# A change to a kernel

A Trainium2 kernel in Tile for eight cores. Each change is traced through the code before it is run; then its result is given, and at the end why.

## The inputs

From the reference program:

~~~python
kernel_name = 'mk_xattn_ffn_d1_seqx_r8_371e19'
~~~

The reference program's inputs, by name, type and shape, before any split over the cores:

~~~text
x: bfloat16 [32, 64, 128]
ctx_1024: bfloat16 [32, 64, 128]
L0_xattn_Wq: bfloat16 [128, 128]
L0_xattn_bq: bfloat16 [128]
L0_xattn_Wk: bfloat16 [128, 128]
L0_xattn_bk: bfloat16 [128]
L0_xattn_Wv: bfloat16 [128, 128]
L0_xattn_bv: bfloat16 [128]
L0_ffn_gate_w: bfloat16 [128, 8]
L0_ffn_gate_b: bfloat16 [8]
L0_ffn_w1: bfloat16 [8, 128, 1024]
L0_ffn_b1: bfloat16 [8, 1024]
L0_ffn_w2: bfloat16 [8, 512, 128]
L0_ffn_b2: bfloat16 [8, 128]
~~~

## The kernel

This version passes the check below.

~~~python
import numpy as np
import ml_dtypes
import concourse.bass as bass
from concourse import mybir
F32 = mybir.dt.float32
BF = mybir.dt.bfloat16
FR = mybir.dt.float32r
ALU = mybir.AluOpType
ACTF = mybir.ActivationFunctionType
S = 64
D = 128
E = 8
def input_shard_spec():
    return {
        "x": (("core_a", "core_b", "hbm"), None, None),
        "ctx_1024": (("core_a", "core_b", "hbm"), None, None),
    }
def _consts():
    s = np.arange(S)
    lam = s / S
    alpha = float(np.clip(1.0 * (1.0 + 0.5 * (1.5 - 2.0) / 2.0), 0.1, 3.0))
    beta = 2 * 1 + 1 - 2 * 1.5
    wave = 1.0 + 0.1 * np.sin(alpha * lam) * np.cos(-2.0 * lam + beta * lam**2)
    sg = lambda z: 1.0 / (1.0 + np.exp(-z))
    gate = lambda z: 0.9 * 0.5 + 0.1 * sg(z)
    msc = 0.4 * gate(0.7) + 0.3 * gate(0.8) + 0.3 * gate(0.6)
    kidx = s.astype(np.float32) + np.float32(1e-10)
    filt = np.exp(1j * 1.5 * np.arctan(np.log(kidx.astype(np.float64))))
    f3 = filt**3
    f3 = (f3 + np.conj(f3[(-s) % S])) / 2
    th = 2 * np.pi * np.outer(s, s) / S
    tr, ti = np.cos(th), -np.sin(th)
    g = f3[:, None] * np.exp(1j * th) / S
    def blk(a):
        z = np.zeros((2 * S, 2 * S))
        z[:S, :S] = a
        z[S:, S:] = a
        return z
    t = np.concatenate([blk(tr), blk(ti)], 1)
    t_hi = t.astype(ml_dtypes.bfloat16)
    t_lo = (t - t_hi.astype(np.float64)).astype(ml_dtypes.bfloat16)
    gm = np.stack([blk(g.real), blk(g.imag), -blk(g.imag)], 1)
    eye = np.eye(32)
    z = np.zeros((32, 32))
    W, X, Y, Z = [np.concatenate([eye if i == j else z for j in range(4)], 0) for i in range(4)]
    a_re, a_im = (W, -X), (X, W)
    b_re, b_im = (Y, Z), (-Z, Y)
    ap_re, ap_im = (W, X), (-X, W)
    nb_re, nb_im = (-Y, Z), (-Z, -Y)
    left = [a_re, a_im, b_re, b_im, nb_re, nb_im, ap_re, ap_im]
    sl = np.concatenate([np.concatenate([c[0] for c in left], 1), np.concatenate([c[1] for c in left], 1)], 1)
    amat = np.eye(128)
    amat[127, :] = -1.0
    amat[127, 127] = 0.0
    sel8 = np.zeros((8, 8, 128))
    for e in range(8):
        sel8[e, e] = 1.0
    wv = np.tile(wave, 2)[:, None]
    bf = lambda a: np.ascontiguousarray(a).astype(ml_dtypes.bfloat16)
    return dict(
        ca=np.concatenate([t_hi, t_lo], 1),
        cb=np.concatenate([bf(sl), bf(amat)], 1),
        cf=np.concatenate([gm.reshape(128, 384), np.eye(128)], 1).astype(np.float32),
        wv=wv.astype(np.float32),
        sel8=bf(sel8), msc=float(msc),
    )
def kernel(tc, ins, outs):
    nc = tc.nc
    C = _consts()
    msc = C["msc"]
    NU = 5
    x_d, c_d, out_d = ins["x"], ins["ctx_1024"], outs[0]
    with tc.sbuf_pool(name="sb", bufs=1) as sb, tc.tile_pool(name="wk", bufs=3) as wk, \
            tc.psum_pool(name="ps", bufs=1) as ps:
        def bank(shape, name, dt=F32):
            return ps.tile(shape, dt, name=name, tag="bank", bufs=4)
        def wbank(shape, name, dt=F32):
            return ps.tile(shape, dt, name=name, tag="wp", bufs=3)
        def const(name, shape, dt, eng):
            h = nc.inline_tensor(np.ascontiguousarray(C[name]), name="cst_" + name)
            t = sb.tile(shape, dt, name=name)
            eng.dma_start(out=t[:], in_=h.ap() if hasattr(h, "ap") else h[:])
            return t
        xs = sb.tile([128, 2, D], BF, name="xs")
        cs = sb.tile([128, 2, D], BF, name="cs")
        nc.sync.dma_start(out=xs[:], in_=x_d[:, :, :].rearrange("(t b) s d -> (b s) t d", t=2))
        nc.scalar.dma_start(out=cs[:], in_=c_d[:, :, :].rearrange("(t b) s d -> (b s) t d", t=2))
        warm = sb.tile([128, 512], BF, name="warm")
        tiny = sb.tile([128, 1], F32, name="tiny")
        ca = const("ca", [128, 512], BF, nc.sync)
        wqkv = sb.tile([128, 3, D], BF, name="wqkv")
        bqkv = sb.tile([128, 3], BF, name="bqkv")
        nc.sync.dma_start(out=wqkv[:, 0, :], in_=ins["L0_xattn_Wk"][:, :])
        cb = const("cb", [128, 640], BF, nc.sync)
        nc.sync.dma_start(out=wqkv[:, 1, :], in_=ins["L0_xattn_Wv"][:, :])
        nc.sync.dma_start(out=wqkv[:, 2, :], in_=ins["L0_xattn_Wq"][:, :])
        wave = const("wv", [128, 1], F32, nc.sync)
        t2 = [ca[:, 0:256], ca[:, 256:512]]
        selm, amat = cb[:, 0:512], cb[:, 512:640]
        gm = sb.tile([128, 384], FR, name="gm")
        gmr, gmi, gmn = gm[:, 0:128], gm[:, 128:256], gm[:, 256:384]
        w1 = sb.tile([128, E, 1024], BF, name="w1")
        w1p = sb.tile([128, E, 1024], BF, name="w1p")
        w2 = sb.tile([128, E, 4, D], BF, name="w2")
        gwb = sb.tile([128, E], BF, name="gwb")
        gbb = sb.tile([1, E], BF, name="gbb")
        b2b = sb.tile([E, D], BF, name="b2b")
        def load_w1(e, n):
            nc.sync.dma_start(out=w1[:, e:e + n, :], in_=ins["L0_ffn_w1"][e:e + n, :, :].rearrange("e d f -> d e f"))
        def load_w2(e, n):
            nc.sync.dma_start(out=w2[:, e:e + n, :, :], in_=ins["L0_ffn_w2"][e:e + n, :, :].rearrange("e (p c) d -> p e c d", c=4))
        load_w1(0, 1)
        nc.sync.dma_start(out=gwb[:], in_=ins["L0_ffn_gate_w"][:, :])
        nc.sync.dma_start(out=gbb[:], in_=ins["L0_ffn_gate_b"][:].rearrange("(o e) -> o e", o=1))
        load_w1(1, 1)
        cf = const("cf", [128, 512], F32, nc.sync)
        eyef = cf[:, 384:512]
        nc.sync.dma_start(out=w1p[127:128, :, :], in_=ins["L0_ffn_b1"][:, :].rearrange("(o e) f -> o e f", o=1))
        for e in (2, 4, 6):
            load_w1(e, 2)
        sel8 = const("sel8", [8, 8, 128], BF, nc.sync)
        nc.sync.dma_start(out=b2b[:], in_=ins["L0_ffn_b2"][:, :])
        load_w2(0, 4)
        load_w2(4, 4)
        half = sb.tile([128, 2], F32, name="half")
        mhalf = sb.tile([128, 2], F32, name="mhalf")
        last = sb.tile([1, 128], BF, name="last")
        bl = sb.tile([128, 3, 128], BF, name="bl")
        ytb = sb.tile([128, 2, 128], BF, name="ytb")
        ytf = sb.tile([128, 2, 128], F32, name="ytf")
        st1 = sb.tile([128, 2, 6], F32, name="st1")
        mv1 = sb.tile([128, 2, 2], F32, name="mv1")
        nrm = sb.tile([128, 2], F32, name="nrm")
        r1 = sb.tile([128, 2], F32, name="r1")
        sv = sb.tile([128, 2], F32, name="sv")
        aw = sb.tile([128, 2], F32, name="aw")
        xq = sb.tile([128, 2, D], FR, name="xq")
        t32 = sb.tile([128, 256], FR, name="t32")
        uc = sb.tile([128, 2, 256], FR, name="uc")
        ux = sb.tile([128, 2, 256], FR, name="ux")
        wkv = sb.tile([128, 2, 384], FR, name="wkv")
        wq = sb.tile([128, 2, 256], FR, name="wq")
        x2 = sb.tile([128, 2, D], F32, name="x2")
        st2 = sb.tile([128, 2, 6], F32, name="st2")
        mv2 = sb.tile([128, 2, 2], F32, name="mv2")
        r2 = sb.tile([128, 2], F32, name="r2")
        y = sb.tile([128, 2, D], F32, name="y")
        gwf = sb.tile([128, E], F32, name="gwf")
        mx = sb.tile([128, 2, 8], F32, name="mx")
        dl = sb.tile([128, 2], F32, name="dl")
        thd = sb.tile([128, 2], F32, name="thd")
        hs = sb.tile([128, 2, E], F32, name="hs")
        e1 = sb.tile([128, 2, E], F32, name="e1")
        G = sb.tile([128, 2, E], F32, name="G")
        gtb = sb.tile([8, 2, 128], BF, name="gtb")
        gB = sb.tile([128, E, 128], BF, name="gB")
        yG = sb.tile([128, E, 128], BF, name="yG")
        acc = sb.tile([128, 2, D], F32, name="acc")
        lg = sb.tile([128, 2, E], F32, name="lg")
        ga = sb.tile([128, 2, E], F32, name="ga")
        gb = sb.tile([128, 2, E], F32, name="gb")
        kv = [sb.tile([128, 384], F32, name="kv%d" % t) for t in range(2)]
        mine = [sb.tile([128, D], BF, name="mine%d" % t) for t in range(2)]
        every = [sb.tile([128, 8, D], BF, name="every%d" % t) for t in range(2)]
        ov = out_d[:, :, :].rearrange("(r t b) s d -> (b s) t r d", r=8, t=2)
        pbig = ps.tile([128, 512], F32, name="pbig")
        pos = pbig[:, 0:128]
        V, A, P, T = nc.vector, nc.scalar, nc.gpsimd, nc.tensor
        def heat(n, cols=512):
            for _ in range(n):
                T.matmul(pbig[:, 0:cols], warm[:, 0:128], warm[:, 0:cols], start=True, stop=True)
        def stats(src, t, st, mv):
            V.bn_stats(out=st[:, t, :], in_=src[:, t, :])
            V.bn_aggr(out=mv[:, t, :], in_=st[:, t, :])
        folds = {}
        def fold(e, j):
            p = wbank([128, 512], "pfw")
            T.matmul(p[:], amat, w1[:, e, 512 * j:512 * j + 512], start=True, stop=True)
            folds[e, j] = p
        def fev(e, j, copy=None):
            p = folds[e, j]
            (copy or A.copy)(out=w1p[0:127, e, 512 * j:512 * j + 512], in_=p[0:127, :])
        tm = {}
        def prod(left, right, nm, ri, eng=None):
            if ri == 0:
                tm[nm] = (wk.tile([128, 2, 2, 128], F32, name="pr" + nm, tag="pr"),
                          wk.tile([128, 2, 2, 2, 32], F32, name="sm" + nm, tag="sm"),
                          wk.tile([128, 2, 2, 32], FR if nm[0] == "d" else F32, name="res" + nm, tag="res" + nm[0]))
            (eng or V).tensor_tensor(
                out=tm[nm][0][:, ri].rearrange("p a (j c) -> p a j c", c=32),
                in0=left.rearrange("p (a j c) -> p a j c", a=2, c=32),
                in1=right.rearrange("p (a r c) -> p a r c", a=2, r=2)[:, :, ri, :].unsqueeze(2).broadcast_to([128, 2, 4, 32]),
                op=ALU.mult)
        def psum2(nm, eng):
            pr, sm, _ = tm[nm]
            eng.tensor_tensor(out=sm[:].rearrange("p r q i c -> p r (q i c)"), in0=pr[:, :, 0, :], in1=pr[:, :, 1, :], op=ALU.add)
        def comb(nm, eng):
            _, sm, res = tm[nm]
            eng.tensor_tensor(out=res[:, :, 0, :], in0=sm[:, 0, :, 0, :], in1=sm[:, 1, :, 1, :], op=ALU.subtract)
            eng.tensor_tensor(out=res[:, :, 1, :], in0=sm[:, 0, :, 1, :], in1=sm[:, 1, :, 0, :], op=ALU.add)
        def flat(nm):
            return tm[nm][2][:].rearrange("p a r c -> p (a r c)")
        def inverse(t):
            pa = bank([128, 128], "patt%d" % t)
            o4 = pa[:].rearrange("p (a i c) -> p a i c", a=2, i=2)
            dq = tm["d%d" % t][2]
            T.matmul(o4[:, :, 1, :], gmi, dq[:, :, 0, :], start=True, stop=False, skip_group_check=True)
            T.matmul(pa[:], gmr, flat("d%d" % t), start=False, stop=False, skip_group_check=True)
            T.matmul(o4[:, :, 0, :], gmn, dq[:, :, 1, :], start=False, stop=True, skip_group_check=True)
            return pa
        def residual(t, pa):
            V.tensor_tensor(out=x2[:, t, 0:96], in0=pa[:, 0:96], in1=xs[:, t, 0:96], op=ALU.add)
            V.tensor_tensor(out=x2[:, t, 96:128], in0=xs[:, t, 96:128], in1=pa[:, 96:128], op=ALU.subtract)
        def rstd2(t):
            V.tensor_scalar(out=r2[:, t:t + 1], in0=mv2[:, t, 1:2], scalar1=1e-5, scalar2=None, op0=ALU.add)
            P.tensor_tensor(out=r2[:, t:t + 1], in0=r2[:, t:t + 1], in1=mhalf[:, 0:1], op=ALU.pow)
        def norm2(t, eng):
            eng.tensor_scalar(out=y[:, t, :], in0=x2[:, t, :], scalar1=mv2[:, t, 0:1], scalar2=r2[:, t:t + 1],
                              op0=ALU.subtract, op1=ALU.mult)
        def transpose(t):
            pyts[t] = bank([128, 128], "pyt0") if t == 0 else wbank([128, 128], "pyt1")
            T.transpose(pyts[t][:], y[:, t, :], eyef)
            A.copy(out=ytb[0:127, t, :], in_=pyts[t][0:127, :])
        pyts = {}
        plg = {}
        def ycopy(t):
            if t == 0:
                V.tensor_copy(out=ytf[0:127, t, :], in_=pyts[t][0:127, :])
            else:
                A.copy(out=ytf[0:127, t, :], in_=pyts[t][0:127, :])
        def logits(t):
            plg[t] = wbank([128, E], "plg")
            T.matmul(plg[t][:], ytf[:, t, :], gwf[:], start=True, stop=True)
        def lcopy(t):
            A.copy(out=lg[:, t, :], in_=plg[t][:])
        def top2(t):
            V.max(out=mx[:, t, :], in_=plg[t][:])
        def choose(t):
            P.tensor_tensor(out=dl[:, t:t + 1], in0=mx[:, t, 0:1], in1=mx[:, t, 1:2], op=ALU.subtract)
            P.tensor_scalar(out=hs[:, t, :], in0=lg[:, t, :], scalar1=mx[:, t, 1:2], scalar2=0.5, op0=ALU.is_ge, op1=ALU.mult)
            P.tensor_scalar(out=ga[:, t, :], in0=lg[:, t, :], scalar1=mx[:, t, 0:1], scalar2=1.0, op0=ALU.is_equal, op1=ALU.mult)
            P.tensor_tensor(out=e1[:, t, :], in0=ga[:, t, :], in1=hs[:, t, :], op=ALU.subtract)
        def weight(t):
            A.activation(out=thd[:, t:t + 1], in_=dl[:, t:t + 1], func=ACTF.Tanh, scale=0.5)
            P.tensor_scalar(out=gb[:, t, :], in0=e1[:, t, :], scalar1=thd[:, t:t + 1], scalar2=1.0, op0=ALU.mult, op1=ALU.mult)
            P.tensor_tensor(out=G[:, t, :], in0=gb[:, t, :], in1=hs[:, t, :], op=ALU.add)
        def gate_t(t):
            pgt = wbank([8, 128], "pgt")
            T.transpose(pgt[:], G[:, t, :], eyef)
            A.copy(out=gtb[:, t, :], in_=pgt[:])
        def b2term(t):
            if t == 0:
                b2p.append(wbank([128, 128], "pb2"))
                T.matmul(b2p[0][:], gtb[:, t, :], b2b[:], start=True, stop=True)
            else:
                T.matmul(pos, gtb[:, t, :], b2b[:], start=True, stop=False)
        b2p = []
        def base0():
            V.tensor_tensor(out=acc[:, 0, :], in0=acc[:, 0, :], in1=b2p[0][:], op=ALU.add)
        def spread(t, e0, n):
            p = wbank([128, 4, 128], "pgb")
            for i in range(n):
                T.matmul(p[:, i, :], sel8[:, e0 + i, :], gtb[:, t, :], start=True, stop=True)
            A.copy(out=gB[:, e0:e0 + n, :], in_=p[:, 0:n, :])
            for i in range(n):
                P.tensor_tensor(out=yG[:, e0 + i, :], in0=ytb[:, t, :], in1=gB[:, e0 + i, :], op=ALU.mult)
        acts = {}
        def upg(t, e):
            act = wk.tile([128, 4, 128], BF, name="act", tag="act", bufs=7)
            wv = w1p[:, e, :].rearrange("d (h p c) -> d h p c", h=2, c=4)
            pg = bank([128, 4, 128], "pg")
            for c in range(4):
                T.matmul(pg[:, c, :], wv[:, 1, :, c], ytb[:, t, :], start=True, stop=True)
            sg = wk.tile([128, 4, 128], BF, name="sg", tag="sg", bufs=4)
            A.activation(out=sg[:], in_=pg[:], func=ACTF.Silu)
            acts[t, e] = [act, None, sg]
        def upx(t, e):
            scaled = t == 1 and e >= NU
            wv = w1p[:, e, :].rearrange("d (h p c) -> d h p c", h=2, c=4)
            px = bank([128, 4, 128], "px")
            for c in range(4):
                T.matmul(px[:, c, :], wv[:, 0, :, c], yG[:, e, :] if scaled else ytb[:, t, :], start=True, stop=True)
            acts[t, e][1] = px
        def mult(t, e):
            act, px, sg = acts[t, e]
            V.tensor_tensor(out=act[:], in0=px[:], in1=sg[:], op=ALU.mult)
        def down(t, e):
            act = acts[t, e][0]
            if t == 1 and e >= NU:
                for c in range(4):
                    T.matmul(pos, act[:, c, :], w2[:, e, c, :], start=False, stop=e == E - 1 and c == 3)
                return
            po = wbank([128, 128], "po")[:]
            for c in range(4):
                T.matmul(po, act[:, c, :], w2[:, e, c, :], start=c == 0, stop=c == 3)
            pos_of[t, e] = po
        pos_of = {}
        def prev(t, e):
            return x2[:, t, :] if e == 0 else acc[:, t, :]
        def gather(t, e):
            sc = wk.tile([128, 128], F32, name="sc", tag="sc", bufs=4)
            A.activation(out=sc[:], in_=pos_of[t, e], func=ACTF.Identity, scale=G[:, t, e:e + 1])
            P.tensor_tensor(out=acc[:, t, :], in0=prev(t, e), in1=sc[:], op=ALU.add)
        def accumulate(t, e):
            V.scalar_tensor_tensor(out=mine[t][:] if e == E - 1 else acc[:, t, :], in0=pos_of[t, e],
                                   scalar=G[:, t, e:e + 1], in1=prev(t, e), op0=ALU.mult, op1=ALU.add)
        def send(t):
            with tc.collective(replica_groups=[list(range(8))], shared_outs=[every[t][:]], sems=1) as cc:
                (recv,) = cc.sems
                cc.remote_dma_broadcast_einops(every[t][:], mine[t][:], remote_sem=recv, repeat="R p f -> S p R f")
                cc.wait_inc(recv, 16, acquire=[every[t][:]])
            nc.sync.dma_start(out=ov[:, t], in_=every[t][:])
        ET = mybir.EngineType
        with tc.manual_schedule(engines={ET.PE, ET.Activation, ET.DVE, ET.Pool}):
            V.memset(warm[:], 0.0)
            A.activation(out=tiny[:], in_=warm[:, 0:1], func=ACTF.Silu)
            V.memset(half[:], 0.5)
            V.memset(mhalf[:], -0.5)
            V.memset(last[:], 0.0)
            V.memset(last[:, 127:128], 1.0)
            V.memset(bl[:], 0.0)
            V.memset(ytb[96:128], 1.0)
            V.memset(ytf[96:128], 1.0)
            heat(6)
            for i, n in enumerate(("k", "v", "q")):
                P.dma_start(out=bqkv[:, i:i + 1], in_=ins["L0_xattn_b" + n][:].rearrange("(p o) -> p o", o=1))
            for t in range(2):
                V.bn_stats(out=st1[:, t, :], in_=xs[:, t, :])
            for t in range(2):
                V.bn_aggr(out=mv1[:, t, :], in_=st1[:, t, :])
            V.reciprocal(out=nrm[:], in_=mv1[:, :, 1])
            V.scalar_tensor_tensor(out=nrm[:], in0=mv1[:, :, 1], scalar=1e-5, in1=nrm[:], op0=ALU.add, op1=ALU.mult)
            V.tensor_scalar(out=r1[:], in0=mv1[:, :, 1], scalar1=1e-5, scalar2=None, op0=ALU.add)
            P.tensor_tensor(out=nrm[:], in0=nrm[:], in1=mhalf[:], op=ALU.pow)
            for b in range(2):
                P.tensor_scalar(out=bl[:, :, 64 * b:64 * b + 1], in0=bqkv[:].rearrange("p (i o) -> p i o", o=1),
                                scalar1=64.0, scalar2=0.0, op0=ALU.mult, op1=ALU.add)
            P.tensor_tensor(out=r1[:], in0=r1[:], in1=mhalf[:], op=ALU.pow)
            P.tensor_tensor(out=t32[:], in0=t2[0], in1=t2[1], op=ALU.add)
            pu = []
            for t in range(2):
                p = wbank([128, 256], "puc%d" % t)
                T.matmul(p[:], cs[:, t, :], t2[0], start=True, stop=False)
                T.matmul(p[:], cs[:, t, :], t2[1], start=False, stop=True)
                pu.append(p)
            A.mul(out=uc[:, 0], in_=pu[0][:], mul=msc)
            pwk = bank([128, 2, 256], "pwk")
            T.matmul(pwk[:].rearrange("p r c -> p (r c)"), wqkv[:, 0, :], selm, start=True, stop=True)
            pwv = bank([128, 2, 128], "pwv")
            T.matmul(pwv[:], wqkv[:, 1, :], selm.rearrange("p (r c) -> p r c", r=2)[:, :, 0:128], start=True, stop=True)
            pwq = bank([128, 512], "pwq")
            T.matmul(pwq[:], wqkv[:, 2, :], selm, start=True, stop=True)
            A.activation(out=sv[:], in_=nrm[:], func=ACTF.Tanh, scale=0.5 * float(np.sqrt(128.0)))
            A.mul(out=uc[:, 1], in_=pu[1][:], mul=msc)
            A.copy(out=wkv[:, :, 0:256], in_=pwk[:])
            A.copy(out=wkv[:, :, 256:384], in_=pwv[:])
            A.copy(out=wq[:].rearrange("p r c -> p (r c)"), in_=pwq[:])
            heat(2, 256)
            V.tensor_scalar(out=sv[:], in0=sv[:], scalar1=-1.95, scalar2=-1.95, op0=ALU.mult, op1=ALU.add)
            for _ in range(10):
                V.scalar_tensor_tensor(out=sv[:], in0=sv[:], scalar=3.9, in1=sv[:], op0=ALU.add, op1=ALU.mult)
            V.tensor_scalar(out=aw[:], in0=sv[:], scalar1=-0.1 / 3.9, scalar2=0.95, op0=ALU.mult, op1=ALU.add)
            V.scalar_tensor_tensor(out=aw[:], in0=aw[:], scalar=wave[:], in1=r1[:], op0=ALU.mult, op1=ALU.mult)
            def center(t):
                V.tensor_scalar(out=xq[:, t, :], in0=xs[:, t, :], scalar1=mv1[:, t, 0:1], scalar2=aw[:, t:t + 1],
                                op0=ALU.subtract, op1=ALU.mult)
            def both(e, j, copy=None):
                fold(e, j)
                fev(e, j, copy)
            for t in range(2):
                p = bank([128, 384], "pkv%d" % t)
                T.matmul(p[:, 0:256], bl[:, 0, :], selm[:, 0:256], start=True, stop=False, skip_group_check=True)
                T.matmul(p[:, 256:384], bl[:, 1, :], selm[:, 0:128], start=False, stop=False, skip_group_check=True)
                T.matmul(p[:], uc[:, t, 0:128], wkv[:, 0, :], start=False, stop=False, skip_group_check=True)
                T.matmul(p[:], uc[:, t, 128:256], wkv[:, 1, :], start=False, stop=True, skip_group_check=True)
                A.copy(out=kv[t][:], in_=p[:])
                both(0, t)
            fold(1, 0)
            fold(1, 1)
            heat(1, 256)
            def factors(t):
                return kv[t][:, 0:256], kv[t][:, 256:384], "m%d" % t
            prod(*factors(0), 0, P)
            center(0)
            prod(*factors(0), 1, V)
            psum2("m0", V)
            comb("m0", V)
            center(1)
            for ri in range(2):
                prod(*factors(1), ri, P)
            psum2("m1", P)
            comb("m1", P)
            P.tensor_copy(out=gm[:], in_=cf[:, 0:384])
            pq = [None, None]
            def transform(t):
                pux = bank([128, 256], "pux%d" % t)
                T.matmul(pux[:], xq[:, t, :], t32[:], start=True, stop=True)
                A.copy(out=ux[:, t, :], in_=pux[:])
            def query(t):
                pq[t] = bank([128, 256], "pq%d" % t)
                T.matmul(pq[t][:], bl[:, 2, :], selm[:, 0:256], start=True, stop=False)
                for ri in range(2):
                    T.matmul(pq[t][:], ux[:, t, 128 * ri:128 * ri + 128], wq[:, ri, :], start=False, stop=ri == 1)
            transform(0)
            fev(1, 0)
            fev(1, 1)
            query(0)
            both(2, 0)
            transform(1)
            both(2, 1)
            query(1)
            fold(3, 0)
            both(3, 1)
            both(4, 0)
            prod(pq[0][:], flat("m0"), "d0", 0)
            prod(pq[0][:], flat("m0"), "d0", 1)
            psum2("d0", V)
            comb("d0", V)
            fev(3, 0, V.tensor_copy)
            pa0 = inverse(0)
            both(4, 1)
            both(5, 0)
            heat(1)
            both(5, 1)
            residual(0, pa0)
            V.bn_stats(out=st2[:, 0, :], in_=x2[:, 0, :])
            V.bn_aggr(out=mv2[:, 0, :], in_=st2[:, 0, :])
            rstd2(0)
            prod(pq[1][:], flat("m1"), "d1", 0)
            prod(pq[1][:], flat("m1"), "d1", 1)
            pgw = wbank([128, E], "pgw")
            T.matmul(pgw[:], amat, gwb[:], start=True, stop=False)
            T.matmul(pgw[:], last[:], gbb[:], start=False, stop=True)
            A.copy(out=gwf[:], in_=pgw[:])
            both(6, 0)
            heat(1)
            norm2(0, V)
            transpose(0)
            heat(1, 256)
            psum2("d1", V)
            ycopy(0)
            comb("d1", V)
            units = [(t, e) for t in range(2) for e in range(E)]
            def step(i, lag=3):
                upg(*units[i])
                if i >= lag:
                    down(*units[i - lag])
                upx(*units[i])
                mult(*units[i])
            upg(0, 0)
            upx(0, 0)
            logits(0)
            lcopy(0)
            top2(0)
            choose(0)
            mult(0, 0)
            weight(0)
            step(1)
            pa1 = inverse(1)
            residual(1, pa1)
            both(6, 1)
            V.bn_stats(out=st2[:, 1, :], in_=x2[:, 1, :])
            step(2)
            V.bn_aggr(out=mv2[:, 1, :], in_=st2[:, 1, :])
            rstd2(1)
            both(7, 0)
            step(3)
            norm2(1, V)
            gather(0, 0)
            both(7, 1)
            step(4)
            transpose(1)
            gather(0, 1)
            step(5)
            ycopy(1)
            gather(0, 2)
            gate_t(0)
            step(6)
            logits(1)
            lcopy(1)
            top2(1)
            choose(1)
            gather(0, 3)
            weight(1)
            b2term(0)
            step(7)
            gather(0, 4)
            step(8)
            gather(0, 5)
            step(9)
            base0()
            gather(0, 6)
            gate_t(1)
            step(10)
            accumulate(0, 7)
            send(0)
            spread(1, NU, E - NU)
            b2term(1)
            step(11)
            gather(1, 0)
            step(12)
            gather(1, 1)
            step(13)
            gather(1, 2)
            for i in (14, 15):
                upg(*units[i])
                upx(*units[i])
                mult(*units[i])
            down(1, 3)
            gather(1, 3)
            down(1, 4)
            gather(1, 4)
            for e in (5, 6, 7):
                down(1, e)
            V.tensor_tensor(out=mine[1][:], in0=pos, in1=acc[:, 1, :], op=ALU.add)
            send(1)
~~~

## The check

Each version is built for the chip and then run in the instruction-level simulator with its race detector on. The run must end, and the outputs must be finite and agree with the reference within bounds. A version can fail by a data race, a semaphore race, a deadlock, NaN or inf, wrong values, a read of memory that it has not written, or a refusal by the build. The simulator fills memory that was never written with NaN and refuses most reads of bytes that still belong to an earlier tile. Tile gives a tile its slot at its first write; tiles of one tag take their slots in the order in which the code first writes them, while other ready work may be reordered; a deadlock over slots is found when the kernel is built. The race detector takes semaphore waits and drains, with what follows from them, as order. Queue order serves between TensorE's matmuls and transposes, except in the row-tile case below; on another engine it does not order a compute instruction's write after an earlier compute instruction's read, whatever the distance. It also counts as data races, when nothing orders them, two engines on one PSUM bank and 32-partition quadrant, reads included; two matmuls from different row tiles of one tiling mode into one bank and quadrant; and two Pool instructions in which different Q7 cores both read or both write the same 16 partitions, the cores being counted from each operand's start partition. A wait on an engine's compute instruction covers its earlier compute instructions. Most reads of SBUF or PSUM bytes last written under another tensor's name are refused, padding included.

## Change 1, to the kernel above

~~~diff
--- before.py
+++ after.py
@@ -68,7 +68,7 @@
     nc = tc.nc
     C = _consts()
     msc = C["msc"]
-    NU = 5
+    NU = 4
     x_d, c_d, out_d = ins["x"], ins["ctx_1024"], outs[0]
     with tc.sbuf_pool(name="sb", bufs=1) as sb, tc.tile_pool(name="wk", bufs=3) as wk, \
             tc.psum_pool(name="ps", bufs=1) as ps:
@@ -401,22 +401,28 @@
                 T.matmul(pq[t][:], bl[:, 2, :], selm[:, 0:256], start=True, stop=False)
                 for ri in range(2):
                     T.matmul(pq[t][:], ux[:, t, 128 * ri:128 * ri + 128], wq[:, ri, :], start=False, stop=ri == 1)
+            def bfold(e, j):
+                p = bank([128, 512], "pfb")
+                T.matmul(p[:], amat, w1[:, e, 512 * j:512 * j + 512], start=True, stop=True)
+                folds[e, j] = p
             transform(0)
+            fold(2, 0)
+            query(0)
             fev(1, 0)
             fev(1, 1)
-            query(0)
-            both(2, 0)
+            fold(2, 1)
             transform(1)
-            both(2, 1)
+            fev(2, 0)
             query(1)
-            fold(3, 0)
+            fev(2, 1)
+            bfold(3, 0)
             both(3, 1)
-            both(4, 0)
             prod(pq[0][:], flat("m0"), "d0", 0)
             prod(pq[0][:], flat("m0"), "d0", 1)
             psum2("d0", V)
             comb("d0", V)
             fev(3, 0, V.tensor_copy)
+            both(4, 0)
             pa0 = inverse(0)
             both(4, 1)
             both(5, 0)
@@ -426,19 +432,23 @@
             V.bn_stats(out=st2[:, 0, :], in_=x2[:, 0, :])
             V.bn_aggr(out=mv2[:, 0, :], in_=st2[:, 0, :])
             rstd2(0)
-            prod(pq[1][:], flat("m1"), "d1", 0)
-            prod(pq[1][:], flat("m1"), "d1", 1)
+            bfold(6, 0)
+            fev(6, 0, V.tensor_copy)
             pgw = wbank([128, E], "pgw")
             T.matmul(pgw[:], amat, gwb[:], start=True, stop=False)
             T.matmul(pgw[:], last[:], gbb[:], start=False, stop=True)
+            both(6, 1)
             A.copy(out=gwf[:], in_=pgw[:])
-            both(6, 0)
-            heat(1)
             norm2(0, V)
+            fold(7, 0)
+            heat(1, 256)
             transpose(0)
+            fev(7, 0)
             heat(1, 256)
+            prod(pq[1][:], flat("m1"), "d1", 0)
+            ycopy(0)
+            prod(pq[1][:], flat("m1"), "d1", 1)
             psum2("d1", V)
-            ycopy(0)
             comb("d1", V)
             units = [(t, e) for t in range(2) for e in range(E)]
             def step(i, lag=3):
@@ -446,71 +456,81 @@
                 if i >= lag:
                     down(*units[i - lag])
                 upx(*units[i])
-                mult(*units[i])
             upg(0, 0)
             upx(0, 0)
+            upg(0, 1)
+            upx(0, 1)
             logits(0)
+            mult(0, 0)
+            top2(0)
             lcopy(0)
-            top2(0)
             choose(0)
-            mult(0, 0)
+            mult(0, 1)
+            step(2)
             weight(0)
-            step(1)
+            fold(7, 1)
             pa1 = inverse(1)
             residual(1, pa1)
-            both(6, 1)
+            mult(0, 2)
+            fev(7, 1)
+            step(3)
             V.bn_stats(out=st2[:, 1, :], in_=x2[:, 1, :])
-            step(2)
+            mult(0, 3)
+            accumulate(0, 0)
+            step(4)
             V.bn_aggr(out=mv2[:, 1, :], in_=st2[:, 1, :])
             rstd2(1)
-            both(7, 0)
-            step(3)
+            mult(0, 4)
+            accumulate(0, 1)
+            step(5)
             norm2(1, V)
-            gather(0, 0)
-            both(7, 1)
-            step(4)
+            mult(0, 5)
+            gather(0, 2)
+            step(6)
             transpose(1)
-            gather(0, 1)
-            step(5)
             ycopy(1)
-            gather(0, 2)
+            mult(0, 6)
+            gather(0, 3)
             gate_t(0)
-            step(6)
+            step(7)
             logits(1)
+            mult(0, 7)
+            top2(1)
             lcopy(1)
-            top2(1)
             choose(1)
-            gather(0, 3)
+            gather(0, 4)
+            b2term(0)
+            step(8)
             weight(1)
-            b2term(0)
-            step(7)
-            gather(0, 4)
-            step(8)
+            mult(1, 0)
             gather(0, 5)
             step(9)
+            mult(1, 1)
+            gather(0, 6)
+            step(10)
+            gate_t(1)
             base0()
-            gather(0, 6)
-            gate_t(1)
-            step(10)
+            mult(1, 2)
             accumulate(0, 7)
             send(0)
             spread(1, NU, E - NU)
             b2term(1)
             step(11)
+            mult(1, 3)
             gather(1, 0)
             step(12)
+            mult(1, 4)
             gather(1, 1)
             step(13)
+            mult(1, 5)
             gather(1, 2)
-            for i in (14, 15):
-                upg(*units[i])
-                upx(*units[i])
-                mult(*units[i])
-            down(1, 3)
+            step(14)
             gather(1, 3)
-            down(1, 4)
-            gather(1, 4)
-            for e in (5, 6, 7):
+            mult(1, 6)
+            upg(1, 7)
+            upx(1, 7)
+            mult(1, 7)
+            for e in (4, 5, 6, 7):
                 down(1, e)
             V.tensor_tensor(out=mine[1][:], in0=pos, in1=acc[:, 1, :], op=ALU.add)
             send(1)
~~~

### Trace

1. Hunks in order.
- `NU` goes 5→4: this touches `upx`, `down`, `spread(1, NU, E - NU)`, `gB`, `yG` and `pos`.
- New `bfold` puts a fold under tag `bank` (4 slots). The folds of experts 1 to 4 are reordered around `transform`/`query`.
- `bfold(6, 0)` is evacuated by VectorE. `both(6,1)`, `fold(7,0)` and `fev(7,0)` move earlier, and `prod d1` moves after `transpose(0)`.
- `mult` leaves `step`. The unit sequence is rewritten, `accumulate(0,0)` and `accumulate(0,1)` replace two gathers, and the tail changes.

2. `NU`. For t=1, e=4..7 are `scaled`. `spread(1, 4, 4)` makes p `[128,4,128]`, 2 KiB per partition, which is one bank. Loop: i=0 uses `sel8[:,4]`, i=3 uses `sel8[:,7]`. `gB[:,4:8]` and `yG[:,4..7]` are written in full. `upx(1,4)` in `step(12)` is the first reader, and spread stands before `step(11)`. Row 127 of `ytb` is 1 by `V.memset(ytb[96:128], 1.0)`, because the copy covers only `0:127`, so the bias row is scaled too. No unwritten byte is read.

3. Sum for t=1. `step(i)` issues `down(units[i-3])`: steps 11, 12, 13 and 14 give (1,0), (1,1), (1,2) and (1,3). Each goes to its own `po`, and gathers 0..3 follow. The final loop gives 4..7 into `pos`. `b2term(1)` opens `pos` with `start=True` before them, and e=7, c=3 stops. After `b2term(1)` no heat writes `pbig`, so no other `first_mm` clears that bank's bits, which the Trainium skill's PSUM page says a starting matmul does for the whole bank. Each expert is counted once.

4. Sum for t=0. `accumulate(0,0)` reads `x2`, and `accumulate(0,1)` reads `acc`. Gathers 2..6 follow steps 5..9, whose downs are (0,2)..(0,6). `base0` adds b2, and `accumulate(0,7)` follows `step(10)`, which issues down (0,7). That is eight experts, b2 and the residual. `accumulate(0,0)` needs `G`: `weight(0)` is printed before `step(3)`. Closed.

5. Is any `mult` lost? Listed: (0,0), (0,1), (0,2) after residual, (0,3)..(0,7), (1,0) after step 8, (1,1), (1,2), (1,3), (1,4), (1,5), (1,6) after `gather(1,3)`, and (1,7). That is sixteen. Each down comes after its mult: `step(3)` needs (0,0), `step(14)` needs (1,3), printed after `step(11)`. None lost.

6. Tag `wp`, 3 slots, at the folds. `fold(1,0)` and `fold(1,1)` are live; the fold(0,*) tiles were freed by ScalarE copies. `fold(2,0)` takes the third slot. `fold(2,1)` is the fourth and must await `fev(1,0)`. ScalarE's queue holds the `ux` copy of t=0, then `fev(1,0)`, `fev(1,1)`. Does the `ux` copy need anything past `fold(2,1)` on TensorE? It needs only `transform(0)`, issued earlier. `query(0)` awaits that copy, also earlier. `fold(2,1)` then gets its slot, `transform(1)` runs, and its copy follows `fev(1,1)`. No cycle.

7. Tag `bank` in the same stretch. `pux0` is freed by its copy; `pq0`, `pux1`, `pq1` and `pfb(3,0)` make at most four with one already freed. `fev(3,0, V.tensor_copy)` comes after `comb("d0")` on VectorE, which needs `query(0)` and m0 only. `patt0` comes next with `pq1`, `pfb(3,0)` and `patt0` live. `pfb(6,0)` joins `pq1` and `patt0`; `residual(0)` frees `patt0`. `pyt0` then needs `norm2(0)`, which sits on VectorE after `fev(6,0)`, whose matmul is already issued. It holds within four.

8. `pq1` now lives past `transpose(0)`. When the units start: `pq1`, `pyt0`, `pg00`, `px00` fill four. `pg01` needs a release. `pg00` goes after silu on ScalarE, queued behind `fev(7,0)`, which depends only on an earlier fold. `px01` needs another: VectorE runs `prod d1 0`, `ycopy(0)`, `prod d1 1`, all fed by earlier TensorE work and by Pool's m1, and these free `pyt0` and `pq1`. No instruction among them waits on `px01`, so TensorE advances.

9. `logits(0)` follows `upx(0,1)`; it reads `ytf` (rows 0:127 from `ycopy(0)`, row 127 from the memset) and `gwf`. VectorE does `mult(0,0)` then `top2(0)`; ScalarE's `lcopy(0)` shares the plg bank and may have to follow top2. top2 waits on silu(0,0), which is ahead of `lcopy(0)` in ScalarE's queue. `step(2)` needs two bank slots, freed by silu(0,1) and the two mults, with `mult(0,1)` after top2, whose logits precede. `inverse(1)` takes `patt1` beside `px02`; VectorE runs `residual(1)` before `mult(0,2)`, and `patt1` needs only one slot, available once `px01` is multiplied. Closed.

10. A middle trip, steps 6 and 7, in `wp`: `po03`, `pyt1`, `pgt`. `transpose(1)` needs `norm2(1)`, printed earlier. ScalarE runs the `ytb` copy, `ycopy(1)`, `gather(0,3)`, then `gtb`. The PSUM tiles that these read all come from earlier TensorE instructions. `po04` waits for a release by those copies. Then `plg`, `pb2`. `pb2` stays held from before `step(8)` to `base0`, leaving two slots: `po05` and `po06` are freed by gathers on ScalarE, then `po07` and `pgt` of t=1 fill three. Spread's `pgb` awaits the `gtb` copy, which depends on `gate_t(1)` alone. `logits(1)` with `mult(0,7)` ahead of `top2(1)` needs silu(0,7), ahead of `lcopy(1)`. No loop.

11. Other tags. `act` 7: the act of unit 13 needs that of unit 6, read by `down(0,6)` in `step(9)`. At the end (1,4)..(1,7) are four. `sg` 4: upg runs at most two ahead of mult. `sc` 4: one per gather. `pr`/`sm` 3: d1 reuses m0's buffers, consumed by `psum2("m0")` and `comb("m0")`.

12. Legality. `V.tensor_copy` from fp32 PSUM to bf16 SBUF is a VectorE read. Pool gets no PSUM operand: its new position feeds from SBUF, `mx`, `lg`, `sc` among others. `accumulate` has one PSUM input. Order across engines on `acc`, `pyt0` and `plg` comes from Tile's tracked accesses, including VectorE's `accumulate(0,1)` before Pool's `gather(0,2)`.

13. Weighing. No fault was met. The riskiest new arrangement is `px01` being written while `pq1` and `pyt0` still hold banks; `ycopy(0)` and `prod(pq[1][:], flat("m1"), "d1", 1)`, both ahead of any mult on VectorE, release them. The forecast is that the version ends cleanly with correct values.

Verdict before the run: it passes the check (chance of passing: 88 in 100).

### Result

The version passed the check.

## Why change 1 passed

A near version deadlocked:

~~~text
concourse.bass_interp.DeadlockException: Deadlock detected!
Tile pfw_302 (needed by I-303, InstMatmult from kernel.py::178) is waiting for a slot of tag 'wp' of pool 'ps' (bufs=3); all of that tag's slots are held by pfw_269, pfw_271, pfw_296.
If the tiles on a line above must be live at the same time, raise bufs= for their tag or give some of them another tag.
Core 0, ins I-305, InstMatmult from kernel.py::397 deadlocked waiting for instruction I-303, InstMatmult from kernel.py::178 to start in instruction I-305
Core 0, ins I-306, InstTensorCopy from kernel.py::398 deadlocked waiting for instruction I-305, InstMatmult from kernel.py::397 to complete in instruction I-306
[cut]
~~~

From that version to this one:

~~~diff
--- before.py
+++ after.py
@@ -409,8 +409,8 @@
             fold(2, 0)
             query(0)
+            fev(1, 0)
+            fev(1, 1)
             fold(2, 1)
             transform(1)
-            fev(1, 0)
-            fev(1, 1)
             fev(2, 0)
             query(1)
~~~

The place that the near version broke is tag `wp`, three slots, around the second fold of expert 2. `fold(1, 0)`, `fold(1, 1)` and `fold(2, 0)` fill them, so `fold(2, 1)` must wait for a release, and only an evacuation gives one. Here `fev(1, 0)` and `fev(1, 1)` stand before `fold(2, 1)` and before `transform(1)`. ScalarE therefore needs only the `ux` copy of t=0, fed by `transform(0)`, before it frees a slot.

The near version printed those two lines after `transform(1)`. Its message says `pfw_302`, needed by I-303, waits for `wp`, whose slots are held by `pfw_269`, `pfw_271` and `pfw_296`: likely the two folds of expert 1 and the first of expert 2. I-305, likely the `pux1` matmul, waits for I-303 to start, and I-306, likely the copy `A.copy(out=ux[:, t, :], in_=pux[:])`, waits for I-305. The message is cut there. By code order the freeing `fev(1, 0)` stood behind that copy on ScalarE, which closes the circle.

The slot rule comes from the message, and the engine order from the code. The build finds it, so no program reaches a chip.

The trace in hindsight. The forecast was right. Step 6 decided it: it counted the three `wp` slots, saw that `fold(2,1)` is the fourth, and checked that `fev(1,0)` waits on nothing behind that fold. The near version's deadlock lies at exactly that place, although step 13 ranked `px01` as the riskiest. The pass bears out, for this build, the slot arguments of steps 7 to 10 on tags `bank` and `wp`, and the numeric sums of steps 3 and 4 within the check's bounds.

To carry over. When folds and their evacuations are reordered under a tag with few slots, check that the evacuation freeing a slot for the next fold does not stand, on its own engine, behind an instruction fed by a matmul queued after that fold.
